# A change to a kernel

A Trainium2 kernel in Tile for eight cores. Each change is traced through the code before it is run; then its result is given, and at the end why.

## The inputs

From the reference program:

~~~python
kernel_name = 'mk_seq_preln_d2_jaxref_r8_e689bf'
~~~

The reference program's inputs, by name, type and shape, before any split over the cores:

~~~text
L0_attn_x: bfloat16 [2, 512, 256]
L0_attn_Wq: bfloat16 [3, 256, 256]
L0_attn_Wk: bfloat16 [3, 256, 256]
L0_attn_Wv: bfloat16 [3, 256, 256]
L0_attn_fc_w: bfloat16 [256, 256]
L0_attn_fc_b: bfloat16 [256]
L0_ffn_W_up: bfloat16 [1024, 256]
L0_ffn_W_gate: bfloat16 [1024, 256]
L0_ffn_W_down: bfloat16 [256, 1024]
L1_attn_W_Q: bfloat16 [16, 256, 128]
L1_attn_W_K: bfloat16 [16, 256, 128]
L1_attn_W_V: bfloat16 [16, 256, 128]
L1_attn_W_O: bfloat16 [16, 128, 256]
L1_attn_b_Q: bfloat16 [16, 128]
L1_attn_b_K: bfloat16 [16, 128]
L1_attn_b_V: bfloat16 [16, 128]
L1_attn_b_O: bfloat16 [256]
L1_ffn_weight: bfloat16 [256, 256]
L1_ffn_bias: bfloat16 [256]
~~~

## The kernel

This version passes the check below. Lines that stand in the diff are not repeated here, as marked.

~~~python
from concourse import mybir
import concourse.bass as bass
# ... lines 3 to 8 stand in the diff
MAGIC = 12582912.0
EPS = 1e-5
def input_shard_spec():
    return {
        "L0_attn_x": ("core_a", None, None),
        "L0_ffn_W_up": (ALL, None),
        "L0_ffn_W_gate": (ALL, None),
        "L0_ffn_W_down": (None, ALL),
        "L1_attn_W_Q": (ALL, None, None),
        "L1_attn_W_K": (ALL, None, None),
        "L1_attn_W_V": (ALL, None, None),
        "L1_attn_b_Q": (ALL, None),
        "L1_attn_b_K": (ALL, None),
        "L1_attn_b_V": (ALL, None),
# ... lines 23 to 189 stand in the diff
            V.tensor_scalar(scl[:], scl[:], 1.0 / 262144.0, 1e-8, O.mult, O.add)
            hp = st.tile([128, 8], F32, name="hp")
            V.tensor_scalar(hp[:], scl[:], 0.5, None, O.mult)
            hn = st.tile([128, 8], F32, name="hn")
# ... lines 194 to 357 stand in the diff
~~~

## The check

Each version is built for the chip and then run in the instruction-level simulator with its race detector on. The run must end, and the outputs must be finite and agree with the reference within bounds. A version can fail by a data race, a semaphore race, a deadlock, NaN or inf, wrong values, a read of memory that it has not written, or a refusal by the build. The simulator fills memory that was never written with NaN and refuses most reads of bytes that still belong to an earlier tile. Tile gives a tile its slot at its first write; tiles of one tag take their slots in the order in which the code first writes them, while other ready work may be reordered; a deadlock over slots is found when the kernel is built.

## Change 1, to the kernel above

~~~diff
--- before.py
+++ after.py
@@ -3,6 +3,7 @@
 A = mybir.ActivationFunctionType
 O = mybir.AluOpType
 X = mybir.AxisListType.X
+EN = mybir.EngineType
 BF = mybir.dt.bfloat16
 F32 = mybir.dt.float32
 ALL = ("core_a", "core_b", "hbm")
@@ -23,167 +24,132 @@
     }
 def kernel(tc, ins, outs):
     nc = tc.nc
-    V, S, G, T = nc.vector, nc.scalar, nc.gpsimd, nc.tensor
+    V, S, G, T, SP = nc.vector, nc.scalar, nc.gpsimd, nc.tensor, nc.sync
     out = outs[0]
     groups = [list(range(8))]
+    sq = 1.0 / (128.0 ** 0.5)
     with (
         tc.sbuf_pool(name="cst", bufs=1) as cp,
-        tc.sbuf_pool(name="wk", bufs=4) as wk,
-        tc.sbuf_pool(name="st", bufs=4) as st,
-        tc.psum_pool(name="ps", bufs=5) as ps,
+        tc.sbuf_pool(name="wk", bufs=3) as wk,
+        tc.sbuf_pool(name="st", bufs=6) as st,
+        tc.psum_pool(name="ps", bufs=2) as ps,
+        tc.psum_pool(name="pa", bufs=2) as pa,
         tc.psum_pool(name="pt", bufs=2) as pt,
+        tc.psum_pool(name="pz", bufs=1) as pz,
         tc.psum_pool(name="px", bufs=1) as px,
+        tc.manual_schedule(engines={EN.PE, EN.Activation, EN.DVE, EN.Pool, EN.SP}),
     ):
-        xb = cp.tile([128, 4, 256], BF, name="xb")
-        nc.sync.dma_start(out=xb[:], in_=ins["L0_attn_x"][0].rearrange("(t p) e -> p t e", p=128))
-        wk0 = cp.tile([128, 3, 2, 256], BF, name="wk0")
-        nc.sync.dma_start(out=wk0[:], in_=ins["L0_attn_Wk"].rearrange("h (c p) e -> p h c e", p=128))
-        wq0 = cp.tile([128, 3, 2, 256], BF, name="wq0")
-        nc.sync.dma_start(out=wq0[:], in_=ins["L0_attn_Wq"].rearrange("h (c p) e -> p h c e", p=128))
-        wu = cp.tile([128, 3, 256], BF, name="wu")
-        nc.sync.dma_start(out=wu[:, 0, :], in_=ins["L0_ffn_W_up"][:, :])
-        nc.sync.dma_start(out=wu[:, 1, :], in_=ins["L0_ffn_W_gate"][:, :])
-        nc.sync.dma_start(out=wu[:, 2, :].rearrange("p (c e) -> p c e", c=2), in_=ins["L0_ffn_W_down"].rearrange("(c p) e -> p c e", p=128))
-        fcw = cp.tile([128, 2, 256], BF, name="fcw")
-        nc.sync.dma_start(out=fcw[:], in_=ins["L0_attn_fc_w"].rearrange("(c p) e -> p c e", p=128))
-        wv0 = cp.tile([128, 3, 2, 256], BF, name="wv0")
-        nc.sync.dma_start(out=wv0[:], in_=ins["L0_attn_Wv"].rearrange("h (c p) e -> p h c e", p=128))
-        rows = cp.tile([1, 3, 256], BF, name="rows")
-        nc.sync.dma_start(out=rows[:, 0, :], in_=ins["L0_attn_fc_b"].rearrange("(a e) -> a e", a=1))
-        nc.sync.dma_start(out=rows[:, 1, :], in_=ins["L1_attn_b_O"].rearrange("(a e) -> a e", a=1))
-        nc.sync.dma_start(out=rows[:, 2, :], in_=ins["L1_ffn_bias"].rearrange("(a e) -> a e", a=1))
-        w1 = cp.tile([128, 3, 2, 2, 128], BF, name="w1")
-        for i, n in enumerate(("Q", "K", "V")):
-            nc.sync.dma_start(out=w1[:, i], in_=ins["L1_attn_W_" + n].rearrange("h (c p) e -> p h c e", p=128))
-        b1r = cp.tile([6, 128], BF, name="b1r")
-        for i, n in enumerate(("Q", "K", "V")):
-            nc.sync.dma_start(out=b1r[2 * i:2 * i + 2, :], in_=ins["L1_attn_b_" + n][:, :])
-        wf = cp.tile([128, 2, 256], BF, name="wf")
-        nc.sync.dma_start(out=wf[:], in_=ins["L1_ffn_weight"].rearrange("(c p) e -> p c e", p=128))
-        wo = cp.tile([128, 16, 256], BF, name="wo")
-        nc.sync.dma_start(out=wo[:], in_=ins["L1_attn_W_O"].rearrange("h p e -> p h e"))
+        def c_(shape, dt, name):
+            return cp.tile(shape, dt, name=name)
+        xb = c_([128, 4, 256], BF, "xb")
+        wk0 = [c_([128, 2, 256], BF, f"wk0{h}") for h in range(3)]
+        wq0 = [c_([128, 2, 256], BF, f"wq0{h}") for h in range(3)]
+        wv0 = c_([128, 3, 2, 256], BF, "wv0")
+        fcw = c_([128, 2, 256], BF, "fcw")
+        wu = c_([128, 3, 256], BF, "wu")
+        rows = c_([1, 3, 256], BF, "rows")
+        w1 = c_([128, 3, 2, 2, 128], BF, "w1")
+        b1r = c_([6, 128], BF, "b1r")
+        wf = c_([128, 2, 256], BF, "wf")
+        wo = c_([128, 16, 256], BF, "wo")
+        ident = c_([128, 128], BF, "ident")
+        identf = c_([128, 128], F32, "identf")
+        cmask = c_([128, 128], BF, "cmask")
+        ones_r = c_([1, 128], BF, "ones_r")
+        ones_f = c_([128, 128], F32, "ones_f")
+        epst = c_([128, 2], F32, "epst")
+        dum = c_([128, 4], F32, "dum")
+        sc_my = c_([128, 8], F32, "sc_my")
+        sc_all = c_([128, 8, 8], F32, "sc_all")
+        q_my = c_([128, 512], BF, "q_my")
+        q_all = c_([128, 8, 512], BF, "q_all")
+        d_my = c_([128, 256], BF, "d_my")
+        d_all = c_([128, 8, 256], BF, "d_all")
+        a_my = c_([128, 8, 256], BF, "a_my")
+        a_all = c_([128, 8, 256], BF, "a_all")
+        x_my = c_([128, 256], BF, "x_my")
+        x_all = c_([128, 8, 2, 128], BF, "x_all")
+        z_my = [c_([128, 8, 128], BF, f"z_my{h}") for h in range(2)]
+        z_all = [c_([128, 8, 128], BF, f"z_all{h}") for h in range(2)]
+        o_my = c_([128, 256], BF, "o_my")
+        o_all = c_([128, 8, 256], BF, "o_all")
+        vv = c_([128, 8, 2, 130], BF, "vv")
+        junk = c_([128, 256], BF, "junk")
+        SP.dma_start(out=xb[:], in_=ins["L0_attn_x"][0].rearrange("(t p) e -> p t e", p=128))
+        SP.dma_start(out=wu[:, 0, :], in_=ins["L0_ffn_W_up"][:, :])
+        SP.dma_start(out=wu[:, 1, :], in_=ins["L0_ffn_W_gate"][:, :])
+        SP.dma_start(out=wu[:, 2, :].rearrange("p (c e) -> p c e", c=2), in_=ins["L0_ffn_W_down"].rearrange("(c p) e -> p c e", p=128))
+        for h in range(3):
+            SP.dma_start(out=wk0[h][:], in_=ins["L0_attn_Wk"][h].rearrange("(c p) e -> p c e", p=128))
+            SP.dma_start(out=wq0[h][:], in_=ins["L0_attn_Wq"][h].rearrange("(c p) e -> p c e", p=128))
+        SP.dma_start(out=rows[:, 0, :], in_=ins["L0_attn_fc_b"].rearrange("(a e) -> a e", a=1))
         pid = T.partition_id()
         own = (pid & 3) * 128
         b4 = pid & 4
-        ident = cp.tile([128, 128], BF, name="ident")
+        V.memset(epst[:, 0:1], EPS)
+        V.memset(epst[:, 1:2], EPS * 127.0 * 127.0)
+        V.memset(dum[:], 1.0)
+        S.activation(dum[:, 0:1], dum[:, 0:1], A.Sqrt)
+        V.memset(sc_my[:], 0.0)
         G.memset(ident[:], 1.0)
         G.affine_select(out=ident[:], in_=ident[:], compare_op=O.is_equal, fill=0.0, base=0, pattern=[[-1, 128]], channel_multiplier=1)
-        cmask = cp.tile([128, 128], BF, name="cmask")
         G.memset(cmask[:], 0.0)
         G.affine_select(out=cmask[:], in_=cmask[:], compare_op=O.is_ge, fill=-100000.0, base=0, pattern=[[-1, 128]], channel_multiplier=1)
-        mhalf = cp.tile([128, 8], F32, name="mhalf")
-        G.memset(mhalf[:], -0.5)
-        ones_r = cp.tile([1, 128], BF, name="ones_r")
         G.memset(ones_r[:], 1.0)
-        ones_f = cp.tile([128, 128], F32, name="ones_f")
         G.memset(ones_f[:], 1.0)
-        sc_my = cp.tile([128, 8], F32, name="sc_my")
-        sc_all = cp.tile([128, 8, 8], F32, name="sc_all")
-        q_my = cp.tile([128, 768], BF, name="q_my")
-        q_all = cp.tile([128, 8, 768], BF, name="q_all")
-        a_my = cp.tile([128, 8, 256], BF, name="a_my")
-        a_all = cp.tile([128, 8, 256], BF, name="a_all")
-        x_my = cp.tile([128, 256], BF, name="x_my")
-        x_all = cp.tile([128, 8, 2, 128], BF, name="x_all")
-        z_my = [cp.tile([128, 8, 128], BF, name=f"z_my{h}") for h in range(2)]
-        z_all = [cp.tile([128, 8, 128], BF, name=f"z_all{h}") for h in range(2)]
-        o_my = cp.tile([128, 256], BF, name="o_my")
-        o_all = cp.tile([128, 8, 256], BF, name="o_all")
-        def rstd_of(mv, n):
-            ve = st.tile([128, 4], F32, name="ve")
-            V.tensor_scalar(ve[:, 0:n], mv[:, :, 1], EPS, None, O.add)
-            rs = st.tile([128, 4], F32, name="rs")
-            G.tensor_tensor(rs[:, 0:n], ve[:, 0:n], mhalf[:, 0:n], O.pow)
-            return rs
+        G.tensor_copy(identf[:], ident[:])
+        G.memset(vv[:, :, :, 128:130], 1.0)
         with tc.collective(
             replica_groups=groups,
-            shared_outs=[sc_all[:], q_all[:], a_all[:], x_all[:], z_all[0][:], z_all[1][:], o_all[:]],
-            sems=7,
+            shared_outs=[sc_all[:], q_all[:], d_all[:], a_all[:], x_all[:], z_all[0][:], z_all[1][:], o_all[:]],
+            sems=8,
         ) as cc:
             sems = cc.sems
-            def gather(k, dst, src, mode="repeat"):
-                if mode == "repeat":
+            def gather(k, dst, src, a2a=False):
+                if a2a:
+                    inc = cc.remote_dma_broadcast_einops(dst, src, remote_sem=sems[k], rearrange="R p S f -> S p R f")
+                else:
                     inc = cc.remote_dma_broadcast_einops(dst, src, remote_sem=sems[k], repeat="R p f -> S p R f")
-                else:
-                    inc = cc.remote_dma_broadcast_einops(dst, src, remote_sem=sems[k], rearrange="R p S f -> S p R f")
                 cc.wait_inc(sems[k], inc, acquire=[dst])
-            V.memset(sc_my[:], 0.0)
-            V.tensor_reduce(sc_my[:, 0:3], wu[:], X, O.add, apply_absolute_value=True)
+            for i in range(3):
+                S.activation(junk[:], wu[:, i, :], A.Abs, accum_out=sc_my[:, i:i + 1])
             gather(0, sc_all[:], sc_my[:])
-            wT_ps = pt.tile([128, 6, 128], BF, name="wT_ps", tag="tp")
+            mv = st.tile([128, 4, 2], F32, name="mv0")
+            bs0 = st.tile([128, 4, 6], F32, name="bs0")
+            for t in range(4):
+                V.bn_stats(bs0[:, t, :], xb[:, t, :])
+            for t in range(4):
+                V.bn_aggr(mv[:, t, :], bs0[:, t, :])
+            sd = st.tile([128, 4], F32, name="sd0")
+            S.activation(sd[:], mv[:, :, 1], A.Sqrt, bias=epst[:, 0:1])
+            S.dma_start(out=fcw[:], in_=ins["L0_attn_fc_w"].rearrange("(c p) e -> p c e", p=128))
+            S.dma_start(out=wv0[:], in_=ins["L0_attn_Wv"].rearrange("h (c p) e -> p h c e", p=128))
+            S.activation(dum[:, 1:2], dum[:, 1:2], A.Exp)
+            rs = st.tile([128, 4], F32, name="rs0")
+            V.reciprocal(rs[:], sd[:])
+            xn = c_([128, 4, 256], BF, "xn")
+            for t in range(4):
+                V.tensor_scalar(xn[:, t, :], xb[:, t, :], mv[:, t, 0:1], rs[:, t:t + 1], O.subtract, O.mult)
+            a_sb = c_([128, 3, 2, 256], BF, "a_sb")
+            for h in range(3):
+                aps = pa.tile([128, 2, 256], F32, name="aps", tag="a")
+                for ec in range(2):
+                    for c in range(2):
+                        T.matmul(aps[:, ec, :], wk0[h][:, c, ec * 128:(ec + 1) * 128], wq0[h][:, c, :], start=c == 0, stop=c == 1)
+                S.mul(a_sb[:, h], aps[:], 1.0 / 16.0)
+            wT_ps = ps.tile([128, 6, 128], BF, name="wT_ps", tag="s")
             for i in range(6):
                 T.transpose(wT_ps[:, i, :], wu[:, i // 2, (i % 2) * 128:(i % 2) * 128 + 128], ident[:])
-            wT = cp.tile([128, 768], BF, name="wT")
+            wT = c_([128, 768], BF, "wT")
             S.copy(wT[:], wT_ps[:].rearrange("p a b -> p (a b)"))
-            mv = st.tile([128, 4, 2], F32, name="mv0")
-            for t in range(4):
-                bs = st.tile([128, 6], F32, name="bs")
-                V.bn_stats(bs[:], xb[:, t, :])
-                V.bn_aggr(mv[:, t, :], bs[:])
-            rs = rstd_of(mv, 4)
-            xn = cp.tile([128, 4, 256], BF, name="xn")
-            for t in range(4):
-                V.tensor_scalar(xn[:, t, :], xb[:, t, :], mv[:, t, 0:1], rs[:, t:t + 1], O.subtract, O.mult)
-            xnT = cp.tile([128, 2, 512], BF, name="xnT")
+            xnT = c_([128, 2, 512], BF, "xnT")
             for t2 in range(2):
                 tp = pt.tile([128, 2, 256], BF, name="tp", tag="tp")
-                for c in range(2):
-                    for t in range(2):
+                for t in range(2):
+                    for c in range(2):
                         T.transpose(tp[:, c, t * 128:(t + 1) * 128], xn[:, 2 * t2 + t, c * 128:(c + 1) * 128], ident[:])
-                (V.tensor_copy if t2 == 0 else S.copy)(xnT[:, :, t2 * 256:(t2 + 1) * 256], tp[:])
-            a_sb = cp.tile([128, 3, 2, 256], BF, name="a_sb")
-            for h in range(3):
-                aps = ps.tile([128, 2, 256], F32, name="aps", tag="b")
-                for ec in range(2):
-                    for c in range(2):
-                        T.matmul(aps[:, ec, :], wk0[:, h, c, ec * 128:(ec + 1) * 128], wq0[:, h, c, :], start=c == 0, stop=c == 1)
-                S.mul(a_sb[:, h], aps[:], 1.0 / 16.0)
-            fcT = cp.tile([128, 2, 256], BF, name="fcT")
-            tp = pt.tile([128, 2, 256], BF, name="tpf", tag="tp")
-            for oc in range(2):
-                for dc in range(2):
-                    T.transpose(tp[:, dc, oc * 128:(oc + 1) * 128], fcw[:, oc, dc * 128:(dc + 1) * 128], ident[:])
-            V.tensor_scalar(fcT[:], tp[:], 1.0 / 3.0, None, O.mult)
-            n_sb = cp.tile([128, 3, 2, 256], BF, name="n_sb")
-            for h in range(3):
-                nps = ps.tile([128, 2, 256], F32, name="nps", tag="b")
-                for ec in range(2):
-                    for c in range(2):
-                        T.matmul(nps[:, ec, :], wv0[:, h, c, ec * 128:(ec + 1) * 128], fcT[:, c, :], start=c == 0, stop=c == 1)
-                V.tensor_copy(n_sb[:, h], nps[:])
-            tt = cp.tile([128, 3, 2, 128], BF, name="tt")
-            for h in range(3):
-                tps = ps.tile([128, 2, 128], F32, name="tps", tag="b")
-                for fc in range(2):
-                    for ec in range(2):
-                        T.matmul(tps[:, fc, :], a_sb[:, h, ec, fc * 128:(fc + 1) * 128], xnT[:, ec, bass.ds(own, 128)], start=ec == 0, stop=ec == 1)
-                (S.copy if h % 2 else V.tensor_copy)(tt[:, h], tps[:])
-            p0 = cp.tile([128, 3, 512], BF, name="p0")
-            vw = cp.tile([128, 3, 256], BF, name="vw")
-            for h in range(3):
-                sps = ps.tile([128, 512], F32, name="sps", tag="b")
-                for c in range(2):
-                    T.matmul(sps[:], tt[:, h, c, :], xnT[:, c, :], start=c == 0, stop=c == 1)
-                nm = st.tile([128, 1], F32, name="nm")
-                V.tensor_reduce(nm[:], sps[:], X, O.max, negate=True)
-                sm = st.tile([128, 1], F32, name="sm")
-                S.activation(p0[:, h, :], sps[:], A.Exp, bias=nm[:], accum_out=sm[:])
-                vps = ps.tile([128, 256], F32, name="vps", tag="b")
-                for c in range(2):
-                    T.matmul(vps[:], xnT[:, c, bass.ds(own, 128)], n_sb[:, h, c, :], start=c == 0, stop=c == 1)
-                ri = st.tile([128, 1], F32, name="ri")
-                V.reciprocal(ri[:], sm[:])
-                V.tensor_scalar(vw[:, h, :], vps[:], ri[:], None, O.mult)
-            for j2 in range(2):
-                ops_ = ps.tile([128, 2, 256], F32, name="ops", tag="b")
-                for j in range(2):
-                    for h in range(3):
-                        jj = 2 * j2 + j
-                        T.matmul(ops_[:, j, :], p0[:, h, jj * 128:(jj + 1) * 128], vw[:, h, :], start=h == 0, stop=h == 2)
-                S.copy(a_my[:, 2 * j2:2 * j2 + 2, :], ops_[:])
-                V.tensor_copy(a_my[:, 4 + 2 * j2:6 + 2 * j2, :], ops_[:])
-            gather(2, a_all[:], a_my[:], "a2a")
-            tot = ps.tile([128, 8, 8], F32, name="tot", tag="b")
+                V.tensor_copy(xnT[:, :, t2 * 256:(t2 + 1) * 256], tp[:])
+            tot = pz.tile([128, 8, 8], F32, name="tot", tag="z")
             T.matmul(tot[:], ones_f[:], sc_all[:], start=True, stop=True)
             scl = st.tile([128, 8], F32, name="scl")
             V.tensor_reduce(scl[:], tot[:].rearrange("p r k -> p k r"), X, O.add)
@@ -194,164 +160,267 @@
             V.tensor_scalar(hn[:], scl[:], -0.5, None, O.mult)
             sgd = st.tile([128, 1], F32, name="sgd")
             V.tensor_tensor(sgd[:], scl[:, 1:2], scl[:, 2:3], O.mult)
-            qn = cp.tile([128, 768], BF, name="qn")
-            for i in range(3):
+            qn = c_([128, 768], BF, "qn")
+            tt = c_([128, 3, 2, 128], BF, "tt")
+            for h in range(3):
+                tps = pa.tile([128, 2, 128], F32, name="tps", tag="a")
+                for fc in range(2):
+                    for ec in range(2):
+                        T.matmul(tps[:, fc, :], a_sb[:, h, ec, fc * 128:(fc + 1) * 128], xnT[:, ec, bass.ds(own, 128)], start=ec == 0, stop=ec == 1)
+                S.copy(tt[:, h], tps[:])
+            for i in range(2):
                 s_ = slice(i * 256, (i + 1) * 256)
                 V.tensor_scalar(qn[:, s_], wT[:, s_], hn[:, i:i + 1], None, O.is_lt)
                 V.scalar_tensor_tensor(q_my[:, s_], wT[:, s_], hp[:, i:i + 1], qn[:, s_], O.is_gt, O.subtract)
             gather(1, q_all[:], q_my[:])
+            p0 = c_([128, 3, 512], BF, "p0")
+            vw = c_([128, 3, 256], BF, "vw")
+            sm0, sp0 = [], []
+            fcT = c_([128, 2, 256], BF, "fcT")
+            n_sb = c_([128, 3, 2, 256], BF, "n_sb")
+            for h in range(3):
+                sps = ps.tile([128, 512], F32, name="sps", tag="s")
+                for c in range(2):
+                    T.matmul(sps[:], tt[:, h, c, :], xnT[:, c, :], start=c == 0, stop=c == 1)
+                nm = st.tile([128, 1], F32, name="nm")
+                V.tensor_reduce(nm[:], sps[:], X, O.max, negate=True)
+                sm = st.tile([128, 1], F32, name="sm")
+                S.activation(p0[:, h, :], sps[:], A.Exp, bias=nm[:], accum_out=sm[:])
+                sm0.append(sm)
+                if h == 0:
+                    tp = pt.tile([128, 2, 256], BF, name="tpf", tag="tp")
+                    for oc in range(2):
+                        for dc in range(2):
+                            T.transpose(tp[:, dc, oc * 128:(oc + 1) * 128], fcw[:, oc, dc * 128:(dc + 1) * 128], ident[:])
+                    V.tensor_scalar(fcT[:], tp[:], 1.0 / 3.0, None, O.mult)
+                nps = pa.tile([128, 2, 256], F32, name="nps", tag="a")
+                for ec in range(2):
+                    for c in range(2):
+                        T.matmul(nps[:, ec, :], wv0[:, h, c, ec * 128:(ec + 1) * 128], fcT[:, c, :], start=c == 0, stop=c == 1)
+                S.copy(n_sb[:, h], nps[:])
+            for h in range(3):
+                vps = pa.tile([128, 256], F32, name="vps", tag="a")
+                for c in range(2):
+                    T.matmul(vps[:], xnT[:, c, bass.ds(own, 128)], n_sb[:, h, c, :], start=c == 0, stop=c == 1)
+                ri = st.tile([128, 1], F32, name="ri")
+                V.reciprocal(ri[:], sm0[h][:])
+                V.tensor_scalar(vw[:, h, :], vps[:], ri[:], None, O.mult)
             xr = px.tile([128, 256], F32, name="xr")
             T.matmul(xr[:], ones_r[:], rows[:, 0, :], start=True, stop=False, skip_group_check=True)
             T.matmul(xr[:], ident[:], xb[:].rearrange("p t e -> p (t e)")[:, bass.ds(own * 2, 256)], start=False, stop=False, skip_group_check=True)
+            for j2 in range(2):
+                ops_ = ps.tile([128, 2, 256], F32, name="ops", tag="s")
+                for j in range(2):
+                    jj = 2 * j2 + j
+                    for h in range(3):
+                        T.matmul(ops_[:, j, :], p0[:, h, jj * 128:(jj + 1) * 128], vw[:, h, :], start=h == 0, stop=h == 2)
+                S.copy(a_my[:, 2 * j2:2 * j2 + 2, :], ops_[:])
+                V.tensor_copy(a_my[:, 4 + 2 * j2:6 + 2 * j2, :], ops_[:])
+            gather(2, a_all[:], a_my[:], True)
+            S.activation(dum[:, 0:1], dum[:, 0:1], A.Sqrt)
+            V.tensor_scalar(qn[:, 512:768], wT[:, 512:768], hn[:, 2:3], None, O.is_lt)
+            V.scalar_tensor_tensor(d_my[:], wT[:, 512:768], hp[:, 2:3], qn[:, 512:768], O.is_gt, O.subtract)
+            gather(3, d_all[:], d_my[:])
+            for i, n in enumerate(("Q", "K", "V")):
+                SP.dma_start(out=b1r[2 * i:2 * i + 2, :], in_=ins["L1_attn_b_" + n][:, :])
+            SP.dma_start(out=rows[:, 1, :], in_=ins["L1_attn_b_O"].rearrange("(a e) -> a e", a=1))
+            SP.dma_start(out=rows[:, 2, :], in_=ins["L1_ffn_bias"].rearrange("(a e) -> a e", a=1))
+            G.memset(w1[0:1, 0, 0, 0, 0:2], 0.0)
+            for i, n in enumerate(("Q", "K", "V")):
+                SP.dma_start(out=w1[:, i], in_=ins["L1_attn_W_" + n].rearrange("h (c p) e -> p h c e", p=128))
+            SP.dma_start(out=wf[:], in_=ins["L1_ffn_weight"].rearrange("(c p) e -> p c e", p=128))
             for j in range(4):
                 T.matmul(xr[:], ident[:], a_all[:].rearrange("p r e -> p (r e)")[:, bass.ds(b4 * 256 + j * 256, 256)], start=False, stop=j == 3, skip_group_check=True)
             def ln_T(dst):
                 bs = st.tile([128, 6], F32, name="bs")
-                mv = st.tile([128, 1, 2], F32, name="mv")
+                mv = st.tile([128, 2], F32, name="mv")
                 V.bn_stats(bs[:], xr[:])
-                V.bn_aggr(mv[:, 0, :], bs[:])
-                rs = rstd_of(mv, 1)
+                V.bn_aggr(mv[:], bs[:])
+                sd = st.tile([128, 1], F32, name="sd")
+                S.activation(sd[:], mv[:, 1:2], A.Sqrt, bias=epst[:, 0:1])
+                rs = st.tile([128, 1], F32, name="rs")
+                V.reciprocal(rs[:], sd[:])
                 xn_ = wk.tile([128, 256], BF, name="xn_")
-                V.tensor_scalar(xn_[:], xr[:], mv[:, 0, 0:1], rs[:, 0:1], O.subtract, O.mult)
+                V.tensor_scalar(xn_[:], xr[:], mv[:, 0:1], rs[:], O.subtract, O.mult)
                 tp = pt.tile([128, 2, 128], BF, name="tpl", tag="tp")
                 for c in range(2):
                     T.transpose(tp[:, c, :], xn_[:, c * 128:(c + 1) * 128], ident[:])
                 V.tensor_copy(dst, tp[:])
             xfT = wk.tile([128, 2, 128], BF, name="xfT")
             ln_T(xfT[:])
-            hT = cp.tile([128, 8, 128], BF, name="hT")
-            for r4 in range(2):
-                up = ps.tile([128, 4, 128], F32, name="up", tag="b")
-                ga = ps.tile([128, 4, 128], F32, name="ga", tag="b")
-                for r in range(4):
-                    rr = 4 * r4 + r
-                    for c in range(2):
-                        T.matmul(up[:, r, :], q_all[:, rr, c * 128:(c + 1) * 128], xfT[:, c, :], start=c == 0, stop=c == 1)
-                for r in range(4):
-                    rr = 4 * r4 + r
-                    for c in range(2):
-                        T.matmul(ga[:, r, :], q_all[:, rr, 256 + c * 128:256 + (c + 1) * 128], xfT[:, c, :], start=c == 0, stop=c == 1)
-                sl = wk.tile([128, 4, 128], BF, name="sl")
-                S.activation(sl[:], up[:], A.Silu, scale=scl[:, 0:1])
-                V.scalar_tensor_tensor(hT[:, 4 * r4:4 * r4 + 4, :].rearrange("p a b -> p (a b)"), ga[:].rearrange("p a b -> p (a b)"), sgd[:], sl[:].rearrange("p a b -> p (a b)"), O.mult, O.mult)
+            S.activation(dum[:, 0:1], dum[:, 0:1], A.Silu)
+            hT = c_([128, 8, 128], BF, "hT")
+            ug = []
+            for k in range(4):
+                p = (ps if k % 2 else pa).tile([128, 2, 2, 128], F32, name="ug", tag="s" if k % 2 else "a")
+                for g in range(2):
+                    for r in range(2):
+                        for c in range(2):
+                            T.matmul(p[:, g, r, :], q_all[:, 2 * k + r, g * 256 + c * 128:g * 256 + (c + 1) * 128], xfT[:, c, :], start=c == 0, stop=c == 1, skip_group_check=True)
+                sl = wk.tile([128, 2, 128], BF, name="sl")
+                S.activation(sl[:], p[:, 0], A.Silu, scale=scl[:, 0:1])
+                V.scalar_tensor_tensor(hT[:, 2 * k:2 * k + 2, :].rearrange("p a b -> p (a b)"), p[:, 1].rearrange("p a b -> p (a b)"), sgd[:], sl[:].rearrange("p a b -> p (a b)"), O.mult, O.mult)
+            S.activation(dum[:, 0:1], dum[:, 0:1], A.Sqrt)
             for r in range(8):
-                T.matmul(xr[:], hT[:, r, :], q_all[:, r, 512:768], start=False, stop=r == 7, skip_group_check=True)
-            b1 = cp.tile([128, 6], F32, name="b1")
+                T.matmul(xr[:], hT[:, r, :], d_all[:, r, :], start=False, stop=r == 7, skip_group_check=True)
+            ln_T(x_my[:].rearrange("p (c t) -> p c t", c=2))
+            S.activation(dum[:, 1:2], dum[:, 1:2], A.Exp)
+            gather(4, x_all[:].rearrange("p r c t -> p r (c t)"), x_my[:])
+            b1 = c_([128, 6], F32, "b1")
             btp = pt.tile([128, 6], BF, name="btp", tag="tp")
             T.transpose(btp[:], b1r[:], ident[0:6, 0:6])
             V.tensor_copy(b1[:], btp[:])
-            sq = 1.0 / (128.0 ** 0.5)
-            ln_T(x_my[:].rearrange("p (c t) -> p c t", c=2))
-            gather(3, x_all[:].rearrange("p r c t -> p r (c t)"), x_my[:])
-            qT = cp.tile([128, 2, 2, 512], BF, name="qT")
-            kT = cp.tile([128, 2, 2, 512], BF, name="kT")
-            vv = cp.tile([128, 8, 256], BF, name="vv")
-            for h in range(2):
-                for b in range(2):
-                    xg = [x_all[:, 4 * b:4 * b + 4, c, :] for c in range(2)]
-                    qps = ps.tile([128, 4, 128], F32, name="qps", tag="b")
-                    for c in range(2):
-                        T.matmul(qps[:], w1[:, 0, h, c, :], xg[c], start=c == 0, stop=c == 1)
-                    V.tensor_scalar(qT[:, h, b, :], qps[:].rearrange("p a b -> p (a b)"), b1[:, h:h + 1], sq, O.add, O.mult)
-                    kps = ps.tile([128, 4, 128], F32, name="kps", tag="b")
-                    for c in range(2):
-                        T.matmul(kps[:], w1[:, 1, h, c, :], xg[c], start=c == 0, stop=c == 1)
-                    S.activation(kT[:, h, b, :], kps[:].rearrange("p a b -> p (a b)"), A.Identity, bias=b1[:, 2 + h:3 + h])
-                    if h == 0:
-                        for t2 in range(2):
-                            vps1 = ps.tile([128, 2, 256], F32, name="vps1", tag="b")
-                            for t in range(2):
-                                for c in range(2):
-                                    T.matmul(vps1[:, t, :], x_all[:, 4 * b + 2 * t2 + t, c, :], w1[:, 2, :, c, :], start=c == 0, stop=c == 1)
-                            (S.copy if t2 else V.tensor_copy)(vv[:, 4 * b + 2 * t2:4 * b + 2 * t2 + 2, :], vps1[:])
-                    zps = ps.tile([128, 512], F32, name="zps", tag="b")
-                    for qt in range(4):
-                        n = 128 * (qt + 1)
-                        sps = ps.tile([128, 512], F32, name="sps1", tag="b")
-                        T.matmul(sps[:, 0:n], qT[:, h, b, qt * 128:(qt + 1) * 128], kT[:, h, b, 0:n], start=True, stop=False, skip_group_check=True)
-                        T.matmul(sps[:, qt * 128:n], ident[:], cmask[:], start=False, stop=True, skip_group_check=True)
-                        nm = st.tile([128, 1], F32, name="nm")
-                        V.tensor_reduce(nm[:], sps[:, 0:n], X, O.max, negate=True)
-                        sm = st.tile([128, 1], F32, name="sm")
-                        pp = wk.tile([128, 512], BF, name="pp")
-                        S.activation(pp[:, 0:n], sps[:, 0:n], A.Exp, bias=nm[:], accum_out=sm[:])
-                        ri = st.tile([128, 1], F32, name="ri")
-                        V.reciprocal(ri[:], sm[:])
-                        dg = wk.tile([128, 128], BF, name="dg")
-                        G.tensor_scalar(dg[:], ident[:], ri[:], None, O.mult)
-                        pTp = pt.tile([128, 512], F32, name="pTp", tag="tp")
-                        for kb in range(qt + 1):
-                            T.matmul(pTp[:, kb * 128:(kb + 1) * 128], pp[:, kb * 128:(kb + 1) * 128], dg[:], start=True, stop=True, skip_group_check=True)
-                        pT = wk.tile([128, 512], BF, name="pT")
-                        V.tensor_copy(pT[:, 0:n], pTp[:, 0:n])
-                        for kb in range(qt + 1):
-                            T.matmul(zps[:, qt * 128:(qt + 1) * 128], vv[:, 4 * b + kb, h * 128:(h + 1) * 128], pT[:, kb * 128:(kb + 1) * 128], start=kb == 0, stop=kb == qt, skip_group_check=True)
-                    S.activation(z_my[h][:, 4 * b:4 * b + 4, :].rearrange("p a b -> p (a b)"), zps[:], A.Identity, bias=b1[:, 4 + h:5 + h])
-                gather(4 + h, z_all[h][:], z_my[h][:], "a2a")
-            T.matmul(xr[:], ones_r[:], rows[:, 1, :], start=False, stop=False, skip_group_check=True)
-            for h in range(2):
-                for r in range(8):
-                    T.matmul(xr[:], z_all[h][:, r, :], wo[:, 2 * r + h, :], start=False, stop=(h == 1 and r == 7), skip_group_check=True)
+            V.tensor_scalar(b1[:, 0:2], b1[:, 0:2], sq, None, O.mult)
             wm = st.tile([128, 2], F32, name="wm")
             V.tensor_reduce(wm[:], wf[:], X, O.max, apply_absolute_value=True)
             wsc = st.tile([128, 2], F32, name="wsc")
             V.tensor_scalar(wsc[:], wm[:], 1e-8, 1.0 / 127.0, O.max, O.mult)
             wiv = st.tile([128, 2], F32, name="wiv")
             V.reciprocal(wiv[:], wsc[:])
-            wqT = cp.tile([128, 2, 256], BF, name="wqT")
+            wqT = c_([128, 2, 256], BF, "wqT")
             tpw = pt.tile([128, 2, 256], BF, name="tpw", tag="tp")
+            dgf = c_([128, 2, 128], F32, "dgf")
             for oc in range(2):
                 t1 = wk.tile([128, 256], F32, name="t1")
-                G.tensor_scalar(t1[:], wf[:, oc, :], wiv[:, oc:oc + 1], -128.0, O.mult, O.max)
-                t2_ = wk.tile([128, 256], F32, name="t2_")
-                G.tensor_scalar(t2_[:], t1[:], 127.0, MAGIC, O.min, O.add)
+                V.tensor_scalar(t1[:], wf[:, oc, :], wiv[:, oc:oc + 1], -128.0, O.mult, O.max)
+                V.tensor_scalar(t1[:], t1[:], 127.0, MAGIC, O.min, O.add)
                 wqo = wk.tile([128, 256], BF, name="wqo")
-                G.tensor_scalar(wqo[:], t2_[:], MAGIC, None, O.subtract)
+                V.tensor_scalar(wqo[:], t1[:], MAGIC, None, O.subtract)
+                V.tensor_scalar(dgf[:, oc, :], identf[:], wsc[:, oc:oc + 1], None, O.mult)
                 for dc in range(2):
                     T.transpose(tpw[:, dc, oc * 128:(oc + 1) * 128], wqo[:, dc * 128:(dc + 1) * 128], ident[:])
             S.copy(wqT[:], tpw[:])
-            dgf = cp.tile([128, 2, 128], F32, name="dgf")
-            for oc in range(2):
-                G.tensor_scalar(dgf[:, oc, :], ident[:], wsc[:, oc:oc + 1], None, O.mult)
-            bcp = ps.tile([128, 256], F32, name="bcp", tag="b")
+            bcp = pz.tile([128, 256], F32, name="bcp", tag="z")
             for oc in range(2):
                 T.matmul(bcp[:, oc * 128:(oc + 1) * 128], ones_f[:], dgf[:, oc, :], start=True, stop=True, skip_group_check=True)
-            wsb = cp.tile([128, 256], F32, name="wsb")
-            V.tensor_copy(wsb[:], bcp[:])
+            wsb = c_([128, 256], F32, "wsb")
+            S.copy(wsb[:], bcp[:])
+            qT = [c_([128, 512], BF, f"qT{u}") for u in range(4)]
+            kT = [c_([128, 512], BF, f"kT{u}") for u in range(4)]
+            units = [(0, 0), (0, 1), (1, 0), (1, 1)]
+            def qk(u):
+                h, b = units[u]
+                for w, dst in ((0, qT[u]), (1, kT[u])):
+                    p = pa.tile([128, 4, 128], F32, name="qkp", tag="a")
+                    for c in range(2):
+                        T.matmul(p[:], w1[:, w, h, c, :], x_all[:, 4 * b:4 * b + 4, c, :], start=c == 0, stop=c == 1)
+                    S.activation(dst[:], p[:].rearrange("p a b -> p (a b)"), A.Identity, bias=b1[:, 2 * w + h:2 * w + h + 1], scale=sq if w == 0 else 1.0)
+            def vproj(b, t2):
+                p = pa.tile([128, 2, 2, 128], F32, name="vp", tag="a")
+                for t in range(2):
+                    for c in range(2):
+                        T.matmul(p[:, t], x_all[:, 4 * b + 2 * t2 + t, c, :], w1[:, 2, :, c, :], start=c == 0, stop=c == 1)
+                S.copy(vv[:, 4 * b + 2 * t2:4 * b + 2 * t2 + 2, :, 0:128], p[:])
+            state = {}
+            def st_S(i):
+                u, qt = divmod(i, 4)
+                n = 128 * (qt + 1)
+                p = ps.tile([128, 512], F32, name="sps1", tag="s")
+                T.matmul(p[:, 0:n], qT[u][:, qt * 128:n], kT[u][:, 0:n], start=True, stop=False, skip_group_check=True)
+                T.matmul(p[:, qt * 128:n], ident[:], cmask[:], start=False, stop=True, skip_group_check=True)
+                nm = st.tile([128, 1], F32, name="nm")
+                V.tensor_reduce(nm[:], p[:, 0:n], X, O.max, negate=True)
+                pp = wk.tile([128, 512], BF, name="pp")
+                S.activation(pp[:, 0:n], p[:, 0:n], A.Exp, bias=nm[:])
+                state[i] = [pp, None]
+            def st_T(i):
+                qt = i % 4
+                n = 128 * (qt + 1)
+                pp = state[i][0]
+                p = pt.tile([128, 512], BF, name="pTp", tag="tp")
+                for kb in range(qt + 1):
+                    T.transpose(p[:, kb * 128:(kb + 1) * 128], pp[:, kb * 128:(kb + 1) * 128], ident[:])
+                pT = wk.tile([128, 512], BF, name="pT")
+                V.tensor_copy(pT[:, 0:n], p[:, 0:n])
+                state[i][1] = pT
+            def st_PV(i):
+                u, qt = divmod(i, 4)
+                h, b = units[u]
+                pT = state[i][1]
+                if qt % 2 == 0:
+                    state["z"] = pz.tile([128, 2, 130], F32, name="zps", tag="z")
+                zp = state["z"]
+                if qt == 0:
+                    state["zs"] = wk.tile([128, 4, 128], BF, name="zs")
+                for kb in range(qt + 1):
+                    T.matmul(zp[:, qt % 2, 0:129], pT[:, kb * 128:(kb + 1) * 128], vv[:, 4 * b + kb, h, 0:129], start=kb == 0, stop=kb == qt, skip_group_check=True)
+                if qt % 2 == 1:
+                    ri = st.tile([128, 2], F32, name="riz")
+                    V.reciprocal(ri[:], zp[:, :, 128])
+                    for k in range(2):
+                        V.tensor_scalar(state["zs"][:, qt - 1 + k, :], zp[:, k, 0:128], ri[:, k:k + 1], None, O.mult)
+            def st_Z(u):
+                h, b = units[u]
+                zs = state["zs"]
+                p = pt.tile([128, 512], BF, name="zTp", tag="tp")
+                for qt in range(4):
+                    T.transpose(p[:, qt * 128:(qt + 1) * 128], zs[:, qt, :], ident[:])
+                S.activation(z_my[h][:, 4 * b:4 * b + 4, :].rearrange("p a b -> p (a b)"), p[:], A.Identity, bias=b1[:, 4 + h:5 + h])
+                if b == 1:
+                    gather(5 + h, z_all[h][:], z_my[h][:], True)
+            qk(0)
+            st_S(0)
+            vproj(0, 0)
+            st_S(1)
+            vproj(0, 1)
+            for i in range(16):
+                u, qt = divmod(i, 4)
+                if qt == 0 and u < 3:
+                    qk(u + 1)
+                if u == 0 and qt in (1, 2):
+                    vproj(1, qt - 1)
+                if i + 2 < 16:
+                    st_S(i + 2)
+                st_T(i)
+                if i >= 1:
+                    st_PV(i - 1)
+                if i == 3:
+                    G.memset(wo[0:1, 0, 0:2], 0.0)
+                if qt == 1 and u > 0:
+                    st_Z(u - 1)
+            st_PV(15)
+            T.matmul(xr[:], ones_r[:], rows[:, 1, :], start=False, stop=False, skip_group_check=True)
+            SP.dma_start(out=wo[:], in_=ins["L1_attn_W_O"].rearrange("h p e -> p h e"))
+            for r in range(8):
+                T.matmul(xr[:], z_all[0][:, r, :], wo[:, 2 * r, :], start=False, stop=False, skip_group_check=True)
+            st_Z(3)
+            S.activation(dum[:, 0:1], dum[:, 0:1], A.Sqrt)
+            for r in range(8):
+                T.matmul(xr[:], z_all[1][:, r, :], wo[:, 2 * r + 1, :], start=False, stop=r == 7, skip_group_check=True)
             bs = st.tile([128, 6], F32, name="bs")
-            mvt = st.tile([128, 1, 2], F32, name="mv")
+            mvt = st.tile([128, 2], F32, name="mv")
             V.bn_stats(bs[:], xr[:])
-            V.bn_aggr(mvt[:, 0, :], bs[:])
-            rs = rstd_of(mvt, 1)
+            V.bn_aggr(mvt[:], bs[:])
+            sd = st.tile([128, 1], F32, name="sd")
+            S.activation(sd[:], mvt[:, 1:2], A.Sqrt, bias=epst[:, 1:2], scale=127.0 * 127.0)
             xc = wk.tile([128, 256], F32, name="xc")
-            V.tensor_scalar(xc[:], xr[:], mvt[:, 0, 0:1], None, O.subtract)
+            V.tensor_scalar(xc[:], xr[:], mvt[:, 0:1], None, O.subtract)
             am = st.tile([128, 1], F32, name="am")
             V.tensor_reduce(am[:], xc[:], X, O.max, apply_absolute_value=True)
+            rs = st.tile([128, 1], F32, name="rs")
+            V.reciprocal(rs[:], sd[:])
             xs = st.tile([128, 1], F32, name="xs")
-            V.tensor_scalar(xs[:], am[:], rs[:, 0:1], 1.0 / 127.0, O.mult, O.mult)
-            V.tensor_scalar(xs[:], xs[:], 1e-12, None, O.max)
+            V.tensor_scalar(xs[:], am[:], rs[:], 1e-12, O.mult, O.max)
             iv = st.tile([128, 1], F32, name="iv")
             V.reciprocal(iv[:], xs[:])
-            V.tensor_scalar(iv[:], iv[:], rs[:, 0:1], None, O.mult)
+            V.tensor_scalar(iv[:], iv[:], rs[:], 127.0, O.mult, O.mult)
             q1 = wk.tile([128, 256], F32, name="q1")
             V.tensor_scalar(q1[:], xc[:], iv[:], -128.0, O.mult, O.max)
             q2 = wk.tile([128, 256], F32, name="q2")
             V.tensor_scalar(q2[:], q1[:], 127.0, MAGIC, O.min, O.add)
-            q3 = wk.tile([128, 256], BF, name="q3")
-            V.tensor_scalar(q3[:], q2[:], MAGIC, None, O.subtract)
-            tpq = pt.tile([128, 2, 128], BF, name="tpq", tag="tp")
+            tpq = pa.tile([128, 2, 128], F32, name="tpq", tag="a")
             for c in range(2):
-                T.transpose(tpq[:, c, :], q3[:, c * 128:(c + 1) * 128], ident[:])
+                T.transpose(tpq[:, c, :], q2[:, c * 128:(c + 1) * 128], identf[:])
             xqT = wk.tile([128, 2, 128], BF, name="xqT")
-            V.tensor_copy(xqT[:], tpq[:])
+            V.tensor_scalar(xqT[:], tpq[:], MAGIC, None, O.subtract)
             T.matmul(xr[:], ones_r[:], rows[:, 2, :], start=False, stop=True, skip_group_check=True)
             xrb = wk.tile([128, 256], F32, name="xrb")
             S.copy(xrb[:], xr[:])
-            yps = ps.tile([128, 256], F32, name="yps", tag="b")
+            yps = ps.tile([128, 256], F32, name="yps", tag="s")
             for c in range(2):
                 T.matmul(yps[:], xqT[:, c, :], wqT[:, c, :], start=c == 0, stop=c == 1)
             y1 = wk.tile([128, 256], F32, name="y1")
             V.scalar_tensor_tensor(y1[:], yps[:], xs[:], wsb[:], O.mult, O.mult)
             V.tensor_tensor(o_my[:], y1[:], xrb[:], O.add)
-            gather(6, o_all[:], o_my[:])
-        nc.sync.dma_start(out=out.rearrange("b (r p) f -> p (b r) f", p=128), in_=o_all[:])
+            gather(7, o_all[:], o_my[:])
+        SP.dma_start(out=out.rearrange("b (r p) f -> p (b r) f", p=128), in_=o_all[:])
~~~

### Trace

1. Hunks, in order.
 - Hunk 1 adds `EN`.
 - Hunk 2 (head): PSUM pools become ps 2, pa 2, pt 2, pz 1, px 1. wk drops from 4 to 3 and st rises from 4 to 6. `manual_schedule` names all five engines.
 - Constants: most tiles of the `cst` pool move to the front. New names are `identf`, `epst`, `dum`, `d_my`, `d_all`, `junk` and a 130-wide `vv`. `wk0` and `wq0` are split per head, and `sems=8`.
 - Layer 0: absolute sums move to ScalarE with `accum_out`, rstd becomes Sqrt plus reciprocal, and the projections are reordered.
 - Hunk 3: the q gather is 512 wide and the down matrix has its own gather 3. `ug` tiles use tags "a" and "s".
 - Layer 1 attention: a pipeline of `st_S`, `st_T`, `st_PV`, `st_Z` over 16 steps, sharing a `state` dict. Softmax sums come from a ones column.
 - Tail: the quantisation scale is folded into Sqrt, an fp32 transpose is used, and gathers are renumbered 4 to 7.

2. PSUM space. 2+2+2+1+1 = 8 banks per partition, which is all there are. `wT_ps` is 6·128·2 = 1536 B, `zps` is 2·130·4 = 1040 B and `ug` is 2048 B. Each fits one bank.

3. Layer 0 scales. `V.memset(sc_my[:], 0.0)` precedes `accum_out=sc_my[:, i:i + 1]` for i = 0, 1, 2, so columns 3 to 7 hold zeros when gathered. The sum over 256 elements per row equals the old absolute reduction. `hp`, `hn` and `sgd` are computed before their uses in `qn`.

4. Slots in layer 0 under program order. Three `aps` tiles use two "a" slots, and each is drained by `S.mul` in its own trip, so trip 2 waits only for trip 0. `sm` keeps three tiles live until `V.reciprocal(ri[:], sm0[h][:])`, and st has six slots. `sps` is released by the Exp of its own trip. No cycle forms.

5. `xr` in the single px bank. Only its first matmul has `start=True`; all later ones add. The Trainium skill's PSUM page says such a start clears the whole bank's bits, and no other tile lives there. The mid-group reads by `ln_T` are ordered by tile dependencies.

6. `ug`: does `start=c == 0` on the next 128 columns damage a finished group? It clears bits, not data, and each earlier group has both its matmuls done. For k = 3 the columns read are `q_all[:, 6..7, ...]`, with up to 512 columns, matching the new `q_all` width. The down part comes from `d_all`, gathered by semaphore 3. Sound.

7. Q and K. `b1[:, 0:2]` is multiplied by `sq`, and the activation gives sq·x + sq·b for w = 0. For w = 1 it uses scale 1 and columns 2 and 3. This equals the old arithmetic.

8. PV arithmetic. `G.memset(vv[:, :, :, 128:130], 1.0)` writes the ones column, and `vproj` writes columns 0:128. Column 128 of `zp` is then the row sum, and `V.reciprocal(ri[:], zp[:, :, 128])` reads both halves, each written by its qt. At qt odd, `start` clears the bits of the even half, but that half is complete. `vproj` calls cover (0,0), (0,1), then (1,0) at i=1 and (1,1) at i=2; batch 1 is first needed by `st_PV(4)` at i=5.

9. Slots of `pp`. At i, `st_S(i+2)` writes a third live tile (i, i+1, i+2). The one from i-1 was last read in `st_T(i-1)`, emitted before. Three slots suffice. `zps` has one slot: at `st_PV` of the next even qt it waits for the two `tensor_scalar` reads emitted in the preceding odd call. That closes too.

10. Which tile does `st_Z` read? It takes `zs = state["zs"]` at call time. `st_PV` with qt == 0 runs `state["zs"] = wk.tile([128, 4, 128], BF, name="zs")`, and writes come only under `if qt % 2 == 1`.
 - i=1: `st_PV(0)` makes zs tile A for unit 0. i=2: `st_PV(1)` writes A[0..1]. i=3: `st_PV(2)` writes nothing to A. i=4: `st_PV(3)` writes A[2..3]; A is complete.
 - i=5: u=1, qt=1. The body reaches `st_PV(i - 1)` = `st_PV(4)` first. Its divmod is (1, 0), so `state["zs"]` becomes tile B, unwritten.
 - Then `if qt == 1 and u > 0: st_Z(u - 1)` calls `st_Z(0)`, which fetches `state["zs"]` = B, not A.

11. Could B be written by then? The first write to B is in `st_PV(5)`, called at i=6, after `st_Z(0)` at i=5. The transposes `T.transpose(p[...], zs[:, qt, :], ident[:])` for qt = 0..3 therefore read B with no writer before them in the code. Dependencies follow code order, so no edge from `st_PV(5)` can protect the read; that write would instead come after it.

12. Repetition. At i=9, `st_PV(8)` makes tile C and `st_Z(1)` reads C. At i=13, `st_PV(12)` makes D and `st_Z(2)` reads D. Only `st_Z(3)`, called after `st_PV(15)`, reads the tile of its own unit. Tiles A, B and C are filled but never read as intended. Three of four units reach `z_my` from unwritten tiles.

13. Could the read wait for ever instead? `st_Z(0)` reads a tile that has not yet had a first write and so has no slot. The printed lines give no semaphore on which the read could wait, so this is a read of unwritten memory rather than a cycle. If it did get through, NaN fill would follow, but the read itself is met first.

14. Tail. `sd` is 127·sqrt(var+eps), `xs` is am/(127·sd0) with sd0 = sqrt(var+eps), and `iv` ends as 127/am, so the scale is right. `q2` and `identf` are both fp32 into an fp32 PSUM tile, and subtracting MAGIC afterwards gives integers. `wo` gets its tiny memset and then the DMA before its reads. Nothing earlier than step 10 fails here.

15. Weighing. Every other place traced closes. The `state["zs"]` replacement is certain on every schedule, since it is fixed by Python order at trace time. The forecast is a refused or flagged read of a `zs` tile that was never written, at `st_Z(0)` in trip i=5. NaN in the output is the less likely label for the same fault.

Verdict before the run: it reads memory that it has not written, or goes out of bounds (chance of passing: 3 in 100).

### Result

The version produced NaN or inf.

~~~text
concourse.bass_interp.WorkerFailure: Worker process crashed during simulation: 1 (exit code 1), 2 (exit code 1), 3 (exit code 1), 4 (exit code 1), 5 (exit code 1), 6 (exit code 1), 7 (exit code 1), 8 (exit code 1)
Worker 1 raised bass_rust.NonfiniteError: zTp_700 has 65536 nan elements, 100%
(The other workers' errors are in this exception's `raised`, and on stderr.)
~~~

## Trying a fix

Step 10 found this fault. `zTp_700` is the output of `st_Z(0)`; its 65536 NaN elements are all of 128 x 512, so all four transposed blocks came from unwritten tile B. The repair keys `zs` by unit, which leaves the pipeline order unchanged.

~~~diff
--- before.py
+++ after.py
@@ -342,5 +342,5 @@
                 zp = state["z"]
                 if qt == 0:
-                    state["zs"] = wk.tile([128, 4, 128], BF, name="zs")
+                    state["zs", u] = wk.tile([128, 4, 128], BF, name="zs")
                 for kb in range(qt + 1):
                     T.matmul(zp[:, qt % 2, 0:129], pT[:, kb * 128:(kb + 1) * 128], vv[:, 4 * b + kb, h, 0:129], start=kb == 0, stop=kb == qt, skip_group_check=True)
@@ -349,8 +349,8 @@
                     V.reciprocal(ri[:], zp[:, :, 128])
                     for k in range(2):
-                        V.tensor_scalar(state["zs"][:, qt - 1 + k, :], zp[:, k, 0:128], ri[:, k:k + 1], None, O.mult)
+                        V.tensor_scalar(state["zs", u][:, qt - 1 + k, :], zp[:, k, 0:128], ri[:, k:k + 1], None, O.mult)
             def st_Z(u):
                 h, b = units[u]
-                zs = state["zs"]
+                zs = state["zs", u]
                 p = pt.tile([128, 512], BF, name="zTp", tag="tp")
                 for qt in range(4):
~~~

`st_Z(0)`, `st_Z(1)` and `st_Z(2)` now read tiles whose four blocks were written by `st_PV(3)`, `st_PV(7)` and `st_PV(11)`. No tile is added; each is read before the next unit's first write at i=6, 10 or 14, so three slots suffice. PSUM stays at 8 banks. The remaining risk is a fault in the output projection, the last gathers or the quantised tail, none of which the stopped run reached; their traced arithmetic closes. Chance of passing: 86 in 100.

The patched version passed the check.

The pass confirms the cause: the patch cures the fault, with no order added and nothing of the change given up. The three lines form one repair. Calling `st_Z(u - 1)` before `st_PV(i - 1)` would be another place to mend. The forecast's "whose four blocks were written by `st_PV(3)`, `st_PV(7)` and `st_PV(11)`" is false: each wrote two blocks, and `st_PV(1)`, `st_PV(5)` and `st_PV(9)` the others. The patched version was not run on a chip.

## Why change 1 failed

The rule comes from the code: a Python key is looked up when `st_Z` is called, and dependencies follow the tile that the lookup returns. Before the change no key stood between the stages: each trip over `h` and `b` made its own `zps` and read it into `z_my` in the same trip.

On a chip the kernel is harmed too (not run): by the code, unit 0's finished tile is never read, and leftover bytes go to `z_my` in its place.

The trace in hindsight. The cause given before the run was right; the kind of failure was not. Steps 10 and 11 decided it, and they hold. Step 13 is false in "but the read itself is met first": the build and the read went through, and the first report was the NaN in `zTp`. Step 15 repeats this with "a refused or flagged read of a `zs` tile" and calls NaN "the less likely label". Step 3 is false in a detail that does not bear on the fault, "before their uses in `qn`": `qn` takes only `hn`, while `hp` is used for `q_my` and `d_my` and `sgd` for `hT`. All three are still computed before those uses. Step 13 rested on a guess about how the unwritten read is reported. The patched version's pass supports the closures of steps 2 to 9 and 14 in the simulator.

To carry over. When a change pipelines stages that pass tiles through a shared dictionary key, list for each trip which stage rebinds the key and whether a later-called stage still needs the previous unit's tile.
